# A change to a kernel

A Trainium2 kernel in Tile for eight cores. Each change is traced through the code before it is run; then its result is given, and at the end why.

## The inputs

From the reference program:

~~~python
kernel_name = 'mk_flamingo_gated_d1_seqx_r4_7e94e8'
~~~

The reference program's inputs, by name, type and shape, before any split over the cores:

~~~text
x: bfloat16 [4, 512, 512]
ctx_1024: bfloat16 [4, 512, 256]
g_xattn: bfloat16 [1]
g_ffn: bfloat16 [1]
L0_xattn_Wq: bfloat16 [128, 256]
L0_xattn_bq: bfloat16 [128]
L0_xattn_Wk: bfloat16 [128, 256]
L0_xattn_bk: bfloat16 [128]
L0_ffn_gate_w: bfloat16 [1408, 512]
L0_ffn_up_w: bfloat16 [1408, 512]
L0_ffn_down_w: bfloat16 [512, 1408]
L0_ffn_gate_s: bfloat16 [1408]
L0_ffn_up_s: bfloat16 [1408]
L0_ffn_down_s: bfloat16 [512]
~~~

## The kernel

This version passes the check below.

~~~python
from concourse import mybir
import concourse.bass as bass
from concourse.masks import make_identity
from concourse.libnrt import (PhysicalAddress, get_dma_mask_from_physical,
                              logical_to_physical_core_id)
BF = mybir.dt.bfloat16
F32 = mybir.dt.float32
ALU = mybir.AluOpType
ACT = mybir.ActivationFunctionType
AX = mybir.AxisListType
GROUPS = [list(range(8))]
NI = 11
def input_shard_spec():
    return {
        "x": (("core_a", "core_b"), "hbm", None),
        "ctx_1024": (("core_a", "core_b"), None, None),
    }
def kernel(tc, ins, outs):
    nc = tc.nc
    with tc.sbuf_pool(name="const", bufs=1) as cp, tc.sbuf_pool(name="work", bufs=3) as wp, \
            tc.psum_pool(name="px", bufs=3) as pxp, tc.psum_pool(name="pa", bufs=2) as pa, \
            tc.psum_pool(name="pb", bufs=3) as pb:
        with tc.manual_schedule():
            body(tc, nc, ins, outs, cp, wp, pxp, pa, pb)
def body(tc, nc, ins, outs, cp, wp, pxp, pa, pb):
    x, ctx = ins["x"], ins["ctx_1024"]
    gw, uw, dw = ins["L0_ffn_gate_w"], ins["L0_ffn_up_w"], ins["L0_ffn_down_w"]
    out = outs[0][:, :, :].rearrange("b (h t p) d -> p (b h) t d", h=2, t=2, p=128)
    V, A, T, G = nc.vector, nc.scalar, nc.tensor, nc.gpsimd
    ctxT = cp.tile([128, 2, 512], BF, name="ctxT")
    gT = cp.tile([128, 4, 1408], BF, name="gT")
    uT = cp.tile([128, 4, 1408], BF, name="uT")
    dT = cp.tile([128, NI, 512], BF, name="dT")
    dT2 = cp.tile([128, NI, 512], BF, name="dT2")
    wqk = cp.tile([128, 2, 256], BF, name="wqk")
    xs = cp.tile([128, 2, 512], BF, name="xs")
    recv = cp.tile([128, 3, 8, 512], BF, name="recv")
    mine = cp.tile([128, 2, 512], BF, name="mine")
    wz = cp.tile([128, 512], BF, name="wz")
    tiny = cp.tile([128, 8], F32, name="tiny")
    xr = x[0].rearrange("(t p) d -> p t d", p=128)
    G.dma_start(out=wqk[:, 1, :], in_=ins["L0_xattn_Wk"][:, :])
    nc.sync.dma_start(out=xs[:, 0, :], in_=xr[:, 0, :])
    A.dma_start(out=wqk[:, 0, :], in_=ins["L0_xattn_Wq"][:, :])
    nc.sync.dma_start_transpose(out=ctxT[:], in_=ctx[0])
    gxb = cp.tile([128, 1], BF, name="gxb")
    A.dma_start(out=gxb[:], in_=ins["g_xattn"][:].partition_broadcast(128))
    nc.sync.dma_start(out=xs[:, 1, :], in_=xr[:, 1, :])
    nc.sync.dma_start_transpose(out=gT[:], in_=gw[:, :])
    for lo, hi in ((0, 640), (640, 1408)):
        nc.sync.dma_start_transpose(out=uT[:, :, lo:hi], in_=uw[lo:hi, :])
    for lo, hi in ((0, 384), (384, 512)):
        nc.sync.dma_start_transpose(out=dT[:, :, lo:hi], in_=dw[lo:hi, :])
    pid = nc.sync.partition_id()
    pid_a = A.partition_id()
    V.memset(wz[:], 0.0)
    V.memset(tiny[:], 0.0)
    V.memset(tiny[:, 4:5], -0.5)
    bqs = cp.tile([128, 1], F32, name="bqs")
    bks = cp.tile([128, 1], F32, name="bks")
    gxf = cp.tile([128, 2], F32, name="gxf")
    gurow = cp.tile([22, 128], BF, name="gurow")
    dsb = cp.tile([128, 512], BF, name="dsb")
    G.dma_start(out=bqs[:], in_=ins["L0_xattn_bq"][:].unsqueeze(1))
    G.dma_start(out=bks[:], in_=ins["L0_xattn_bk"][:].unsqueeze(1))
    ident = cp.tile([128, 128], BF, name="ident")
    make_identity(nc, ident[:])
    mh = cp.tile([128, 2], F32, name="mh")
    G.memset(mh[:], -0.5)
    A.activation(tiny[:, 1:2], tiny[:, 0:1], ACT.Exp)
    px0 = [pxp.tile([128, 512], F32, name="px", tag="px") for _ in range(2)]
    px1 = pxp.tile([128, 512], F32, name="px", tag="px")
    def spin(n):
        for _ in range(n):
            T.matmul(px0[1][:], wz[:, 0:128], wz[:], start=True, stop=True)
    spin(5)
    wT = cp.tile([128, 2, 2, 128], BF, name="wT")
    ptw = pb.tile([128, 2, 2, 128], BF, name="pbt", tag="pb")
    st1 = cp.tile([128, 2, 6], F32, name="st1")
    mv1 = cp.tile([128, 2, 2], F32, name="mv1")
    ve1 = cp.tile([128, 2], F32, name="ve1")
    z1 = cp.tile([128, 2], F32, name="z1")
    tg = cp.tile([128, 2], F32, name="tg")
    ln1 = cp.tile([128, 2, 512], BF, name="ln1")
    for i in range(2):
        for c in range(2):
            T.transpose(ptw[:, i, c, :], wqk[:, i, c * 128:(c + 1) * 128], ident[:])
    spin(1)
    V.bn_stats(st1[:, 0, :], xs[:, 0, :])
    def ln1stats(t):
        V.bn_aggr(mv1[:, t, :], st1[:, t, :])
        V.tensor_scalar(ve1[:, t:t + 1], mv1[:, t, 1:2], 1e-5, None, ALU.add)
        G.tensor_tensor(z1[:, t:t + 1], ve1[:, t:t + 1], mh[:, 0:1], ALU.pow)
    ln1stats(0)
    V.tensor_copy(wT[:], ptw[:])
    V.tensor_scalar(ln1[:, 0, :], xs[:, 0, :], mv1[:, 0, 0:1], z1[:, 0:1], ALU.subtract, ALU.mult)
    V.bn_stats(st1[:, 1, :], xs[:, 1, :])
    G.dma_start(out=gxf[:, 1:2], in_=ins["g_ffn"][:].partition_broadcast(128))
    G.dma_start(out=gurow[0:11, :], in_=ins["L0_ffn_gate_s"][:].rearrange("(j p) -> j p", p=128))
    G.dma_start(out=gurow[11:22, :], in_=ins["L0_ffn_up_s"][:].rearrange("(j p) -> j p", p=128))
    qT = cp.tile([128, 512], BF, name="qT")
    kT = cp.tile([128, 512], BF, name="kT")
    pq0 = pb.tile([128, 512], F32, name="pb", tag="pb")
    pk = [pa.tile([128, 512], F32, name="ps", tag="ps"), pb.tile([128, 512], F32, name="pb", tag="pb")]
    pq = pa.tile([128, 512], F32, name="ps", tag="ps")
    for h in range(2):
        for c in range(2):
            T.matmul(pk[h][:, 0:256], wT[:, 1, c, :], ctxT[:, c, h * 256:(h + 1) * 256],
                     start=(c == 0), stop=(c == 1))
    for c in range(2):
        T.matmul(pq0[:, 0:128], wT[:, 0, c, :], ctxT[:, c, 0:128], start=(c == 0), stop=(c == 1))
    for c in range(2):
        T.matmul(pq[:, 128:512], wT[:, 0, c, :], ctxT[:, c, 128:512], start=(c == 0), stop=(c == 1))
    for h in range(2):
        A.activation(kT[:, h * 256:(h + 1) * 256], pk[h][:, 0:256], ACT.Identity, bias=bks[:])
    A.activation(tg[:, 0:1], gxb[:], ACT.Tanh)
    V.tensor_scalar(qT[:, 0:128], pq0[:, 0:128], bqs[:], None, ALU.add)
    A.activation(qT[:, 128:512], pq[:, 128:512], ACT.Identity, bias=bqs[:])
    identg = cp.tile([128, 128], BF, name="identg")
    ln1stats(1)
    V.tensor_scalar(identg[:], ident[:], tg[:, 0:1], None, ALU.mult)
    G.tensor_scalar(ln1[:, 1, :], xs[:, 1, :], mv1[:, 1, 0:1], z1[:, 1:2], ALU.subtract, ALU.mult)
    G.dma_start(out=dsb[:], in_=ins["L0_ffn_down_s"][:].partition_broadcast(128))
    nm, sm, P, dg, ptp = {}, {}, {}, {}, {}
    pe = {0: px1, 3: px1}
    def energy(i):
        if i not in pe:
            pe[i] = pa.tile([128, 512], F32, name="ps", tag="ps")
        T.matmul(pe[i][:], qT[:, i * 128:(i + 1) * 128], kT[:], start=True, stop=True)
    def rowmax(i):
        nm[i] = cp.tile([128, 1], F32, name=f"nm{i}")
        V.reduce_max(nm[i][:], pe[i][:], AX.X, negate=True)
    def expo(i):
        P[i] = cp.tile([128, 512], BF, name=f"P{i}")
        sm[i] = cp.tile([128, 1], F32, name=f"sm{i}")
        A.activation(P[i][:], pe[i][:], ACT.Exp, bias=nm[i][:], accum_out=sm[i][:])
    def diag(*ii):
        rr = []
        for i in ii:
            dg[i] = cp.tile([128, 128], BF, name=f"dg{i}")
            r = cp.tile([128, 1], F32, name=f"r{i}")
            rr.append(r)
            V.reciprocal(r[:], sm[i][:])
        for i, r in zip(ii, rr):
            V.tensor_scalar(dg[i][:], identg[:], r[:], None, ALU.mult)
    PT = cp.tile([128, 4, 512], BF, name="PT")
    def ptrans(i):
        if i == 0:
            ptp[i] = pb.tile([128, 4, 128], F32, name="pb", tag="pb")
        else:
            ptp[i] = pa.tile([128, 4, 128], F32, name="ps", tag="ps")
        for j in range(4):
            T.matmul(ptp[i][:, j, :], P[i][:, j * 128:(j + 1) * 128], dg[i][:], start=True, stop=True)
    lnT = cp.tile([128, 4, 256], BF, name="lnT")
    def xm(t, lo, hi, dst):
        T.matmul(dst, ident[:], xs[:, t, lo:hi], start=True, stop=False)
        for j in range(4):
            T.matmul(dst, lnT[:, j, t * 128:(t + 1) * 128], PT[:, j, lo:hi], start=False, stop=(j == 3))
    xt0 = ((px0[0], 0, 384), (px0[1], 384, 512))
    def xm0(i):
        dst = px0[0][:, i * 128:(i + 1) * 128] if i < 3 else px0[1][:, 0:128]
        for j in range(4):
            T.matmul(dst, lnT[:, j, 0:128], PT[:, j, i * 128:(i + 1) * 128], start=False, stop=(i >= 2 and j == 3))
    def transpose4(src, t):
        p = pb.tile([128, 4, 128], BF, name="pbt", tag="pb")
        for j in range(4):
            T.transpose(p[:, j, :], src[:, t, j * 128:(j + 1) * 128], ident[:])
        return p
    gus = cp.tile([128, 22], F32, name="gus")
    energy(0)
    p0 = transpose4(ln1, 0)
    A.activation(lnT[:, :, 0:128], p0[:], ACT.Copy)
    energy(1)
    rowmax(0)
    energy(2)
    expo(0)
    rowmax(1)
    expo(1)
    rowmax(2)
    spin(3)
    expo(2)
    energy(3)
    rowmax(3)
    expo(3)
    for p, lo, hi in xt0:
        T.matmul(p[:, 0:hi - lo], ident[:], xs[:, 0, lo:hi], start=True, stop=False)
    diag(0, 1)
    diag(2)
    p1 = transpose4(ln1, 1)
    ptrans(0)
    ptrans(1)
    ptrans(2)
    A.activation(PT[:, :, 0:128], ptp[0][:], ACT.Copy)
    diag(3)
    V.tensor_copy(PT[:, :, 128:256], ptp[1][:])
    A.activation(PT[:, :, 256:384], ptp[2][:], ACT.Copy)
    pt3 = []
    for h in range(2):
        if h == 0:
            p = pb.tile([128, 2, 128], F32, name="pb", tag="pb")[:]
        else:
            p = px1[:, 0:256].rearrange("p (a b) -> p a b", a=2)
        pt3.append(p)
        for j in range(2):
            T.matmul(p[:, j, :], P[3][:, (2 * h + j) * 128:(2 * h + j + 1) * 128], dg[3][:], start=True, stop=True)
    xm0(0)
    xm0(1)
    xm0(2)
    V.tensor_copy(PT[:, 0:2, 384:512], pt3[0])
    A.activation(PT[:, 2:4, 384:512], pt3[1], ACT.Copy)
    A.activation(lnT[:, :, 128:256], p1[:], ACT.Copy)
    xm0(3)
    A.activation(tg[:, 1:2], gxf[:, 1:2], ACT.Tanh)
    A.activation(tiny[:, 3:4], tiny[:, 2:3], ACT.Silu)
    st2 = cp.tile([128, 2, 2, 6], F32, name="st2")
    mv2 = cp.tile([128, 2, 2], F32, name="mv2")
    z2 = cp.tile([128, 2], F32, name="z2")
    ln2 = cp.tile([128, 2, 512], BF, name="ln2")
    hT = cp.tile([128, 4, 256], BF, name="hT")
    def ln2first(t, src):
        V.bn_stats(st2[:, t, 0, :], src)
        V.tensor_scalar(st2[:, t, 0, 2:3], st2[:, t, 0, 2:3], 512 * 1e-5, None, ALU.add)
    def ln2last(t, src):
        V.bn_stats(st2[:, t, 1, :], src)
        V.bn_aggr(mv2[:, t, :], st2[:, t, :, :])
        G.tensor_tensor(z2[:, t:t + 1], mv2[:, t, 1:2], mh[:, 0:1], ALU.pow)
    ln2first(0, px0[0][:, 0:384])
    ln2last(0, px0[1][:, 0:128])
    nmean = cp.tile([128, 1], F32, name="nmean")
    V.tensor_scalar(nmean[:], mv2[:, 0, 0:1], -1.0, None, ALU.mult)
    V.tensor_scalar(ln2[:, 0, 0:384], px0[0][:, 0:384], mv2[:, 0, 0:1], None, ALU.subtract)
    A.activation(ln2[:, 0, 384:512], px0[1][:, 0:128], ACT.Identity, bias=nmean[:])
    pgs = pa.tile([128, 22], BF, name="ps", tag="ps")
    T.transpose(pgs[:], gurow[:], ident[0:22, 0:22])
    xm(1, 0, 256, px1[:, 0:256])
    xm(1, 256, 512, px1[:, 256:512])
    dz = cp.tile([128, 128], BF, name="dz")
    V.tensor_scalar(dz[:], ident[:], z2[:, 0:1], None, ALU.mult)
    ph = []
    for j in range(4):
        if j < 3:
            p = pb.tile([128, 128], F32, name="pb", tag="pb")
        else:
            p = pa.tile([128, 128], F32, name="ps", tag="ps")
        T.matmul(p[:], ln2[:, 0, j * 128:(j + 1) * 128], dz[:], start=True, stop=True)
        ph.append(p)
    for j in range(4):
        if j % 2 == 0:
            V.tensor_copy(hT[:, j, 0:128], ph[j][:])
        else:
            A.activation(hT[:, j, 0:128], ph[j][:], ACT.Copy)
    V.tensor_copy(gus[:, 0:11], pgs[:, 0:11])
    V.tensor_scalar(gus[:, 11:22], pgs[:, 11:22], tg[:, 1:2], None, ALU.mult)
    hd = cp.tile([128, NI, 256], BF, name="hd")
    def gateup(t, i):
        if i % 5 in (1, 3):
            pg = pa.tile([128, 2, 128], F32, name="ps", tag="ps")
        else:
            pg = pb.tile([128, 2, 128], F32, name="pb", tag="pb")
        sl = slice(t * 128, (t + 1) * 128)
        for a, w in enumerate((gT, uT)):
            for k in range(4):
                T.matmul(pg[:, a, :], w[:, k, i * 128:(i + 1) * 128], hT[:, k, sl],
                         start=(k == 0), stop=(k == 3))
        sg = wp.tile([128, 128], BF, name="sg")
        A.activation(sg[:], pg[:, 0, :], ACT.Silu, scale=gus[:, i:i + 1])
        V.scalar_tensor_tensor(hd[:, i, sl], pg[:, 1, :], gus[:, 11 + i:12 + i], sg[:], ALU.mult, ALU.mult)
    def down(t, lo, hi, w):
        po = pa.tile([128, 512], F32, name="ps", tag="ps")
        for i in range(NI):
            T.matmul(po[:, 0:hi - lo], hd[:, i, t * 128:(t + 1) * 128], w[:, i, lo:hi],
                     start=(i == 0), stop=(i == NI - 1))
        return po
    for i in range(NI):
        gateup(0, i)
        if i == 2:
            ln2first(1, px1[:, 0:256])
        if i == 4:
            ln2last(1, px1[:, 256:512])
        if i == 6:
            V.tensor_scalar(ln2[:, 1, 0:256], px1[:, 0:256], mv2[:, 1, 0:1], z2[:, 1:2], ALU.subtract, ALU.mult)
        if i == 7:
            V.tensor_scalar(ln2[:, 1, 256:512], px1[:, 256:512], mv2[:, 1, 0:1], z2[:, 1:2], ALU.subtract, ALU.mult)
    nc.sync.dma_start_transpose(out=hT[:, :, 128:256], in_=ln2[:, 1, :])
    for i in range(6):
        G.tensor_tensor(dT2[:, i, :], dT[:, i, :], dsb[:], ALU.mult)
    G.tensor_copy(tiny[:, 5:6], hT[:, 0, 128:129])
    pieces = ((0, 0, 512), (1, 0, 256), (1, 256, 512))
    with tc.collective(replica_groups=GROUPS, shared_outs=[recv[:]], sems=3) as cc:
        for n, (t, lo, hi) in enumerate(pieces):
            if n == 0:
                f = wp.tile([128, 512], F32, name="f")
                for p, l2, h2 in xt0:
                    po = down(0, l2, h2, dT)
                    V.tensor_tensor(f[:, l2:h2], po[:, 0:h2 - l2], dsb[:, l2:h2], ALU.mult)
                    V.tensor_tensor(mine[:, 0, l2:h2], f[:, l2:h2], p[:, 0:h2 - l2], ALU.add)
                    if l2 == 0:
                        for i in range(6, 9):
                            V.tensor_tensor(dT2[:, i, :], dT[:, i, :], dsb[:], ALU.mult)
                for i in range(9, NI):
                    V.tensor_tensor(dT2[:, i, :], dT[:, i, :], dsb[:], ALU.mult)
            else:
                if n == 1:
                    for i in range(NI):
                        gateup(1, i)
                    x1 = cp.tile([128, 512], F32, name="x1")
                    A.activation(x1[:], px1[:], ACT.Copy)
                for a, b in (((lo, hi),) if n == 1 else ((lo, lo + 128), (lo + 128, hi))):
                    po = down(1, a, b, dT2)
                    V.tensor_tensor(mine[:, 1, a:b], po[:, 0:b - a], x1[:, a:b], ALU.add)
            for arm in tc.SwitchCoreId([mybir.EngineType.Pool], n=128):
                lg = arm.logical
                rank = lg % 8
                base = lg - rank
                p0 = logical_to_physical_core_id(base, arm.node_id_4)
                if rank == 0:
                    n_inc = 0
                    for rr in range(1, 8):
                        pr = logical_to_physical_core_id(base + rr, arm.node_id_4)
                        n_inc += bin(get_dma_mask_from_physical(pr, p0)).count("1")
                    cc.wait_entry_barrier(synchronizes=[])
                    cc.wait_inc(cc.sems[n], n_inc, acquire=[recv[:, n, :, 0:hi - lo]])
                else:
                    pa0 = PhysicalAddress.from_phys(p0, node_id=arm.node_id_4)
                    cc.remote_dma(recv[:, n, rank, 0:hi - lo], mine[:, t, lo:hi], remote_sem=cc.sems[n],
                                  pid=pa0.pnc, routing_id=pa0.rid,
                                  dma_engine_mask=get_dma_mask_from_physical(int(arm) % 128, p0))
    first = pid == 0
    first_a = pid_a == 0
    for n, (t, lo, hi) in enumerate(pieces):
        A.dma_start(out=out[:, 0, t, lo:hi], in_=mine[:, t, lo:hi], cond=first_a)
        nc.sync.dma_start(out=out[:, 1:8, t, lo:hi], in_=recv[:, n, 1:8, 0:hi - lo], cond=first)
~~~

## The check

Each version is built for the chip and then run in the instruction-level simulator with its race detector on. The run must end, and the outputs must be finite and agree with the reference within bounds. A version can fail by a data race, a semaphore race, a deadlock, NaN or inf, wrong values, a read of memory that it has not written, or a refusal by the build. The simulator fills memory that was never written with NaN and refuses most reads of bytes that still belong to an earlier tile. Tile gives a tile its slot at its first write; tiles of one tag take their slots in the order in which the code first writes them, while other ready work may be reordered; a deadlock over slots is found when the kernel is built.

## Change 1, to the kernel above

~~~diff
--- before.py
+++ after.py
@@ -18,7 +18,7 @@
 def kernel(tc, ins, outs):
     nc = tc.nc
     with tc.sbuf_pool(name="const", bufs=1) as cp, tc.sbuf_pool(name="work", bufs=3) as wp, \
-            tc.psum_pool(name="px", bufs=3) as pxp, tc.psum_pool(name="pa", bufs=2) as pa, \
+            tc.psum_pool(name="px", bufs=4) as pxp, tc.psum_pool(name="pa", bufs=1) as pa, \
             tc.psum_pool(name="pb", bufs=3) as pb:
         with tc.manual_schedule():
             body(tc, nc, ins, outs, cp, wp, pxp, pa, pb)
@@ -70,6 +70,7 @@
     A.activation(tiny[:, 1:2], tiny[:, 0:1], ACT.Exp)
     px0 = [pxp.tile([128, 512], F32, name="px", tag="px") for _ in range(2)]
     px1 = pxp.tile([128, 512], F32, name="px", tag="px")
+    px2 = pxp.tile([128, 512], F32, name="px", tag="px")
     def spin(n):
         for _ in range(n):
             T.matmul(px0[1][:], wz[:, 0:128], wz[:], start=True, stop=True)
@@ -102,7 +103,7 @@
     kT = cp.tile([128, 512], BF, name="kT")
     pq0 = pb.tile([128, 512], F32, name="pb", tag="pb")
     pk = [pa.tile([128, 512], F32, name="ps", tag="ps"), pb.tile([128, 512], F32, name="pb", tag="pb")]
-    pq = pa.tile([128, 512], F32, name="ps", tag="ps")
+    pq = px2
     for h in range(2):
         for c in range(2):
             T.matmul(pk[h][:, 0:256], wT[:, 1, c, :], ctxT[:, c, h * 256:(h + 1) * 256],
@@ -116,144 +117,165 @@
     A.activation(tg[:, 0:1], gxb[:], ACT.Tanh)
     V.tensor_scalar(qT[:, 0:128], pq0[:, 0:128], bqs[:], None, ALU.add)
     A.activation(qT[:, 128:512], pq[:, 128:512], ACT.Identity, bias=bqs[:])
-    identg = cp.tile([128, 128], BF, name="identg")
     ln1stats(1)
-    V.tensor_scalar(identg[:], ident[:], tg[:, 0:1], None, ALU.mult)
+    ones = cp.tile([128, 128], BF, name="ones")
+    om = cp.tile([128, 128], BF, name="om")
+    lnT = cp.tile([128, 4, 258], BF, name="lnT")
+    G.memset(ones[:], 1.0)
+    G.memset(om[:], 1.0 / 512)
+    G.memset(lnT[:, :, 128:130], 1.0)
     G.tensor_scalar(ln1[:, 1, :], xs[:, 1, :], mv1[:, 1, 0:1], z1[:, 1:2], ALU.subtract, ALU.mult)
     G.dma_start(out=dsb[:], in_=ins["L0_ffn_down_s"][:].partition_broadcast(128))
-    nm, sm, P, dg, ptp = {}, {}, {}, {}, {}
-    pe = {0: px1, 3: px1}
+    nm, dgm, pe, et = {}, {}, {0: px1, 2: px2}, {0: px0[0], 1: px0[1]}
+    def transposes(src, t, p, j0, j1):
+        for j in range(j0, j1):
+            T.transpose(p[:, j - j0, :], src[:, t, j * 128:(j + 1) * 128], ident[:])
+        return p
     def energy(i):
-        if i not in pe:
+        if i == 1:
             pe[i] = pa.tile([128, 512], F32, name="ps", tag="ps")
+        elif i == 3:
+            pe[i] = pb.tile([128, 512], F32, name="pb", tag="pb")
         T.matmul(pe[i][:], qT[:, i * 128:(i + 1) * 128], kT[:], start=True, stop=True)
     def rowmax(i):
         nm[i] = cp.tile([128, 1], F32, name=f"nm{i}")
         V.reduce_max(nm[i][:], pe[i][:], AX.X, negate=True)
+    def diag(i):
+        dgm[i] = cp.tile([128, 128], BF, name=f"dgm{i}")
+        if i % 2 == 0:
+            A.activation(dgm[i][:], ident[:], ACT.Copy, scale=nm[i][:])
+        else:
+            V.tensor_scalar(dgm[i][:], ident[:], nm[i][:], None, ALU.mult)
+    def energyT(i):
+        if i >= 2:
+            et[i] = pb.tile([128, 512], F32, name="pb", tag="pb")
+        for j in range(4):
+            T.matmul(et[i][:, j * 128:(j + 1) * 128], kT[:, j * 128:(j + 1) * 128], qT[:, i * 128:(i + 1) * 128],
+                     start=True, stop=False)
+    def submax(i):
+        for j in range(4):
+            T.matmul(et[i][:, j * 128:(j + 1) * 128], ones[:], dgm[i][:], start=False, stop=True)
+    PT = cp.tile([128, 4, 512], BF, name="PT")
     def expo(i):
-        P[i] = cp.tile([128, 512], BF, name=f"P{i}")
-        sm[i] = cp.tile([128, 1], F32, name=f"sm{i}")
-        A.activation(P[i][:], pe[i][:], ACT.Exp, bias=nm[i][:], accum_out=sm[i][:])
-    def diag(*ii):
-        rr = []
-        for i in ii:
-            dg[i] = cp.tile([128, 128], BF, name=f"dg{i}")
-            r = cp.tile([128, 1], F32, name=f"r{i}")
-            rr.append(r)
-            V.reciprocal(r[:], sm[i][:])
-        for i, r in zip(ii, rr):
-            V.tensor_scalar(dg[i][:], identg[:], r[:], None, ALU.mult)
-    PT = cp.tile([128, 4, 512], BF, name="PT")
-    def ptrans(i):
-        if i == 0:
-            ptp[i] = pb.tile([128, 4, 128], F32, name="pb", tag="pb")
-        else:
-            ptp[i] = pa.tile([128, 4, 128], F32, name="ps", tag="ps")
+        A.activation(PT[:, :, i * 128:(i + 1) * 128], et[i][:].rearrange("p (j m) -> p j m", j=4), ACT.Exp)
+    x1T = cp.tile([128, 4, 256], BF, name="x1T")
+    sq = cp.tile([128, 4, 256], BF, name="sq")
+    rs = cp.tile([128, 4], F32, name="rs")
+    xc = cp.tile([128, 4, 256], BF, name="xc")
+    hT = cp.tile([128, 4, 256], BF, name="hT")
+    x1r = cp.tile([128, 2, 512], BF, name="x1r")
+    m2 = cp.tile([128, 2, 128], F32, name="m2")
+    va = cp.tile([128, 2, 128], F32, name="va")
+    z2 = cp.tile([128, 2, 128], F32, name="z2")
+    gus = cp.tile([128, 22], F32, name="gus")
+    mhw = cp.tile([128, 128], F32, name="mhw")
+    def xpos(i):
+        p = px1 if i < 2 else px2
+        return p, (i % 2) * 129
+    def xmT(i, t):
+        if t == 0:
+            p, c = xpos(i)
+            dst, rhs = p[:, c:c + 129], lnT[:, :, 0:129]
+        else:
+            dst, rhs = px0[1][:, i * 128:(i + 1) * 128], lnT[:, :, 130:258]
         for j in range(4):
-            T.matmul(ptp[i][:, j, :], P[i][:, j * 128:(j + 1) * 128], dg[i][:], start=True, stop=True)
-    lnT = cp.tile([128, 4, 256], BF, name="lnT")
-    def xm(t, lo, hi, dst):
-        T.matmul(dst, ident[:], xs[:, t, lo:hi], start=True, stop=False)
+            T.matmul(dst, PT[:, j, i * 128:(i + 1) * 128], rhs[:, j, :], start=(j == 0), stop=(j == 3))
+    def residual(i, t):
+        sl = slice(t * 128, (t + 1) * 128)
+        if t == 0:
+            p, c = xpos(i)
+            V.reciprocal(rs[:, i:i + 1], p[:, c + 128:c + 129])
+            src = p[:, c:c + 128]
+        else:
+            src = px0[1][:, i * 128:(i + 1) * 128]
+        V.scalar_tensor_tensor(x1T[:, i, sl], src, rs[:, i:i + 1], xTp[:, i, sl], ALU.mult, ALU.add)
+        if t == 0:
+            V.tensor_tensor(sq[:, i, sl], x1T[:, i, sl], x1T[:, i, sl], ALU.mult)
+    def sums(i, t):
+        sl = slice(t * 128, (t + 1) * 128)
+        T.matmul(px0[0][:, t * 256:t * 256 + 128], om[:], x1T[:, i, sl], start=(i == 0), stop=(i == 3))
+        T.matmul(px0[0][:, t * 256 + 128:t * 256 + 256], om[:], sq[:, i, sl], start=(i == 0), stop=(i == 3))
+    def rstd(t):
+        mean, msq = px0[0][:, t * 256:t * 256 + 128], px0[0][:, t * 256 + 128:t * 256 + 256]
+        A.activation(m2[:, t, :], mean, ACT.Square) if t == 1 else \
+            V.tensor_copy(m2[:, t, :], mean)
+        if t == 0:
+            V.scalar_tensor_tensor(va[:, t, :], mean, -1.0, m2[:, t, :], ALU.mult, ALU.mult)
+            V.tensor_tensor(va[:, t, :], va[:, t, :], msq, ALU.add)
+        else:
+            V.tensor_tensor(va[:, t, :], msq, m2[:, t, :], ALU.subtract)
+        V.tensor_scalar(va[:, t, :], va[:, t, :], 0.0, 1e-5, ALU.max, ALU.add)
+        G.tensor_tensor(z2[:, t, :], va[:, t, :], mhw[:], ALU.pow)
+    def centre(t, j0, j1):
+        mean = px0[0][:, t * 256:t * 256 + 128]
+        sl = slice(t * 128, (t + 1) * 128)
+        V.tensor_tensor(xc[:, j0:j1, sl], x1T[:, j0:j1, sl],
+                        mean.unsqueeze(1).broadcast_to([128, j1 - j0, 128]), ALU.subtract)
+    def scale(t, j, eng):
+        sl = slice(t * 128, (t + 1) * 128)
+        eng.tensor_tensor(hT[:, j, sl], xc[:, j, sl], z2[:, t, :], ALU.mult)
+    G.memset(mhw[:], -0.5)
+    energy(0)
+    p0 = transposes(ln1, 0, pb.tile([128, 4, 128], BF, name="pbt", tag="pb"), 0, 4)
+    A.activation(lnT[:, :, 0:128], p0[:], ACT.Copy, scale=tg[:, 0:1])
+    energy(1)
+    energy(2)
+    energy(3)
+    rowmax(0)
+    diag(0)
+    rowmax(1)
+    diag(1)
+    energyT(0)
+    energyT(1)
+    energyT(2)
+    submax(0)
+    expo(0)
+    rowmax(2)
+    energyT(3)
+    xTp = pa.tile([128, 4, 256], BF, name="pst", tag="ps")
+    for t in range(2):
         for j in range(4):
-            T.matmul(dst, lnT[:, j, t * 128:(t + 1) * 128], PT[:, j, lo:hi], start=False, stop=(j == 3))
-    xt0 = ((px0[0], 0, 384), (px0[1], 384, 512))
-    def xm0(i):
-        dst = px0[0][:, i * 128:(i + 1) * 128] if i < 3 else px0[1][:, 0:128]
-        for j in range(4):
-            T.matmul(dst, lnT[:, j, 0:128], PT[:, j, i * 128:(i + 1) * 128], start=False, stop=(i >= 2 and j == 3))
-    def transpose4(src, t):
-        p = pb.tile([128, 4, 128], BF, name="pbt", tag="pb")
-        for j in range(4):
-            T.transpose(p[:, j, :], src[:, t, j * 128:(j + 1) * 128], ident[:])
-        return p
-    gus = cp.tile([128, 22], F32, name="gus")
-    energy(0)
-    p0 = transpose4(ln1, 0)
-    A.activation(lnT[:, :, 0:128], p0[:], ACT.Copy)
-    energy(1)
-    rowmax(0)
-    energy(2)
-    expo(0)
-    rowmax(1)
+            T.transpose(xTp[:, j, t * 128:(t + 1) * 128], xs[:, t, j * 128:(j + 1) * 128], ident[:])
+    submax(1)
+    diag(2)
     expo(1)
-    rowmax(2)
-    spin(3)
+    rowmax(3)
+    diag(3)
+    xmT(0, 0)
+    submax(2)
     expo(2)
-    energy(3)
-    rowmax(3)
+    submax(3)
+    p1a = transposes(ln1, 1, px1[:, 384:512].bitcast(BF).rearrange("p (a b) -> p a b", a=2), 0, 2)
+    p1b = transposes(ln1, 1, px2[:, 384:512].bitcast(BF).rearrange("p (a b) -> p a b", a=2), 2, 4)
     expo(3)
-    for p, lo, hi in xt0:
-        T.matmul(p[:, 0:hi - lo], ident[:], xs[:, 0, lo:hi], start=True, stop=False)
-    diag(0, 1)
-    diag(2)
-    p1 = transpose4(ln1, 1)
-    ptrans(0)
-    ptrans(1)
-    ptrans(2)
-    A.activation(PT[:, :, 0:128], ptp[0][:], ACT.Copy)
-    diag(3)
-    V.tensor_copy(PT[:, :, 128:256], ptp[1][:])
-    A.activation(PT[:, :, 256:384], ptp[2][:], ACT.Copy)
-    pt3 = []
-    for h in range(2):
-        if h == 0:
-            p = pb.tile([128, 2, 128], F32, name="pb", tag="pb")[:]
-        else:
-            p = px1[:, 0:256].rearrange("p (a b) -> p a b", a=2)
-        pt3.append(p)
-        for j in range(2):
-            T.matmul(p[:, j, :], P[3][:, (2 * h + j) * 128:(2 * h + j + 1) * 128], dg[3][:], start=True, stop=True)
-    xm0(0)
-    xm0(1)
-    xm0(2)
-    V.tensor_copy(PT[:, 0:2, 384:512], pt3[0])
-    A.activation(PT[:, 2:4, 384:512], pt3[1], ACT.Copy)
-    A.activation(lnT[:, :, 128:256], p1[:], ACT.Copy)
-    xm0(3)
+    residual(0, 0)
+    xmT(1, 0)
+    residual(1, 0)
+    sums(0, 0)
+    A.activation(lnT[:, 0:2, 130:258], p1a, ACT.Copy, scale=tg[:, 0:1])
+    A.activation(lnT[:, 2:4, 130:258], p1b, ACT.Copy, scale=tg[:, 0:1])
+    xmT(2, 0)
+    residual(2, 0)
+    sums(1, 0)
+    xmT(3, 0)
+    residual(3, 0)
+    sums(2, 0)
+    sums(3, 0)
+    rstd(0)
+    centre(0, 0, 4)
+    for i in range(4):
+        xmT(i, 1)
+    pgs = px1[:, 260:272].bitcast(BF)[:, 0:22]
+    T.transpose(pgs, gurow[:], ident[0:22, 0:22])
     A.activation(tg[:, 1:2], gxf[:, 1:2], ACT.Tanh)
     A.activation(tiny[:, 3:4], tiny[:, 2:3], ACT.Silu)
-    st2 = cp.tile([128, 2, 2, 6], F32, name="st2")
-    mv2 = cp.tile([128, 2, 2], F32, name="mv2")
-    z2 = cp.tile([128, 2], F32, name="z2")
-    ln2 = cp.tile([128, 2, 512], BF, name="ln2")
-    hT = cp.tile([128, 4, 256], BF, name="hT")
-    def ln2first(t, src):
-        V.bn_stats(st2[:, t, 0, :], src)
-        V.tensor_scalar(st2[:, t, 0, 2:3], st2[:, t, 0, 2:3], 512 * 1e-5, None, ALU.add)
-    def ln2last(t, src):
-        V.bn_stats(st2[:, t, 1, :], src)
-        V.bn_aggr(mv2[:, t, :], st2[:, t, :, :])
-        G.tensor_tensor(z2[:, t:t + 1], mv2[:, t, 1:2], mh[:, 0:1], ALU.pow)
-    ln2first(0, px0[0][:, 0:384])
-    ln2last(0, px0[1][:, 0:128])
-    nmean = cp.tile([128, 1], F32, name="nmean")
-    V.tensor_scalar(nmean[:], mv2[:, 0, 0:1], -1.0, None, ALU.mult)
-    V.tensor_scalar(ln2[:, 0, 0:384], px0[0][:, 0:384], mv2[:, 0, 0:1], None, ALU.subtract)
-    A.activation(ln2[:, 0, 384:512], px0[1][:, 0:128], ACT.Identity, bias=nmean[:])
-    pgs = pa.tile([128, 22], BF, name="ps", tag="ps")
-    T.transpose(pgs[:], gurow[:], ident[0:22, 0:22])
-    xm(1, 0, 256, px1[:, 0:256])
-    xm(1, 256, 512, px1[:, 256:512])
-    dz = cp.tile([128, 128], BF, name="dz")
-    V.tensor_scalar(dz[:], ident[:], z2[:, 0:1], None, ALU.mult)
-    ph = []
+    A.activation(gus[:], pgs, ACT.Copy)
+    G.tensor_scalar(gus[:, 11:22], gus[:, 11:22], tg[:, 1:2], None, ALU.mult)
     for j in range(4):
-        if j < 3:
-            p = pb.tile([128, 128], F32, name="pb", tag="pb")
-        else:
-            p = pa.tile([128, 128], F32, name="ps", tag="ps")
-        T.matmul(p[:], ln2[:, 0, j * 128:(j + 1) * 128], dz[:], start=True, stop=True)
-        ph.append(p)
-    for j in range(4):
-        if j % 2 == 0:
-            V.tensor_copy(hT[:, j, 0:128], ph[j][:])
-        else:
-            A.activation(hT[:, j, 0:128], ph[j][:], ACT.Copy)
-    V.tensor_copy(gus[:, 0:11], pgs[:, 0:11])
-    V.tensor_scalar(gus[:, 11:22], pgs[:, 11:22], tg[:, 1:2], None, ALU.mult)
+        scale(0, j, V)
     hd = cp.tile([128, NI, 256], BF, name="hd")
     def gateup(t, i):
-        if i % 5 in (1, 3):
+        if i % 4 == 3:
             pg = pa.tile([128, 2, 128], F32, name="ps", tag="ps")
         else:
             pg = pb.tile([128, 2, 128], F32, name="pb", tag="pb")
@@ -265,68 +287,86 @@
         sg = wp.tile([128, 128], BF, name="sg")
         A.activation(sg[:], pg[:, 0, :], ACT.Silu, scale=gus[:, i:i + 1])
         V.scalar_tensor_tensor(hd[:, i, sl], pg[:, 1, :], gus[:, 11 + i:12 + i], sg[:], ALU.mult, ALU.mult)
-    def down(t, lo, hi, w):
-        po = pa.tile([128, 512], F32, name="ps", tag="ps")
+    def down(t, lo, hi, w, po):
         for i in range(NI):
             T.matmul(po[:, 0:hi - lo], hd[:, i, t * 128:(t + 1) * 128], w[:, i, lo:hi],
                      start=(i == 0), stop=(i == NI - 1))
         return po
     for i in range(NI):
         gateup(0, i)
-        if i == 2:
-            ln2first(1, px1[:, 0:256])
-        if i == 4:
-            ln2last(1, px1[:, 256:512])
-        if i == 6:
-            V.tensor_scalar(ln2[:, 1, 0:256], px1[:, 0:256], mv2[:, 1, 0:1], z2[:, 1:2], ALU.subtract, ALU.mult)
+        if i == 0:
+            for j in range(4):
+                residual(j, 1)
+            G.tensor_tensor(sq[:, :, 128:256], x1T[:, :, 128:256], x1T[:, :, 128:256], ALU.mult)
         if i == 7:
-            V.tensor_scalar(ln2[:, 1, 256:512], px1[:, 256:512], mv2[:, 1, 0:1], z2[:, 1:2], ALU.subtract, ALU.mult)
-    nc.sync.dma_start_transpose(out=hT[:, :, 128:256], in_=ln2[:, 1, :])
-    for i in range(6):
+            for j in range(4):
+                sums(j, 1)
+            rstd(1)
+            centre(1, 0, 4)
+        if i == 9:
+            for j in range(4):
+                scale(1, j, V)
+    for j in range(4):
+        nc.sync.dma_start_transpose(out=x1r[:, :, j * 128:(j + 1) * 128], in_=x1T[:, j, :])
+    for i in range(7):
         G.tensor_tensor(dT2[:, i, :], dT[:, i, :], dsb[:], ALU.mult)
-    G.tensor_copy(tiny[:, 5:6], hT[:, 0, 128:129])
+    A.activation(recv[:, 0, 0, 0:4], x1r[:, 1, 0:512:128], ACT.Copy)
+    pid_g = G.partition_id()
     pieces = ((0, 0, 512), (1, 0, 256), (1, 256, 512))
-    with tc.collective(replica_groups=GROUPS, shared_outs=[recv[:]], sems=3) as cc:
+    subs = (((0, 1, 8),), ((1, 1, 4), (2, 4, 6), (3, 6, 8)), ((4, 1, 4), (5, 4, 6), (6, 6, 8)))
+    with tc.collective(replica_groups=GROUPS, shared_outs=[recv[:]], sems=9) as cc:
         for n, (t, lo, hi) in enumerate(pieces):
             if n == 0:
                 f = wp.tile([128, 512], F32, name="f")
-                for p, l2, h2 in xt0:
-                    po = down(0, l2, h2, dT)
+                pos = [pa.tile([128, 512], F32, name="ps", tag="ps"), pb.tile([128, 512], F32, name="pb", tag="pb")]
+                for po, l2, h2 in ((pos[0], 0, 384), (pos[1], 384, 512)):
+                    down(0, l2, h2, dT, po)
+                    if l2 == 0:
+                        for i in range(7, NI):
+                            V.tensor_tensor(dT2[:, i, :], dT[:, i, :], dsb[:], ALU.mult)
                     V.tensor_tensor(f[:, l2:h2], po[:, 0:h2 - l2], dsb[:, l2:h2], ALU.mult)
-                    V.tensor_tensor(mine[:, 0, l2:h2], f[:, l2:h2], p[:, 0:h2 - l2], ALU.add)
-                    if l2 == 0:
-                        for i in range(6, 9):
-                            V.tensor_tensor(dT2[:, i, :], dT[:, i, :], dsb[:], ALU.mult)
-                for i in range(9, NI):
-                    V.tensor_tensor(dT2[:, i, :], dT[:, i, :], dsb[:], ALU.mult)
+                    V.tensor_tensor(mine[:, 0, l2:h2], f[:, l2:h2], x1r[:, 0, l2:h2], ALU.add)
             else:
                 if n == 1:
                     for i in range(NI):
                         gateup(1, i)
-                    x1 = cp.tile([128, 512], F32, name="x1")
-                    A.activation(x1[:], px1[:], ACT.Copy)
                 for a, b in (((lo, hi),) if n == 1 else ((lo, lo + 128), (lo + 128, hi))):
-                    po = down(1, a, b, dT2)
-                    V.tensor_tensor(mine[:, 1, a:b], po[:, 0:b - a], x1[:, a:b], ALU.add)
+                    if a == 0:
+                        po = pa.tile([128, 512], F32, name="ps", tag="ps")
+                    else:
+                        po = pb.tile([128, 512], F32, name="pb", tag="pb")
+                    down(1, a, b, dT2, po)
+                    V.tensor_tensor(mine[:, 1, a:b], po[:, 0:b - a], x1r[:, 1, a:b], ALU.add)
             for arm in tc.SwitchCoreId([mybir.EngineType.Pool], n=128):
                 lg = arm.logical
                 rank = lg % 8
                 base = lg - rank
                 p0 = logical_to_physical_core_id(base, arm.node_id_4)
                 if rank == 0:
-                    n_inc = 0
-                    for rr in range(1, 8):
-                        pr = logical_to_physical_core_id(base + rr, arm.node_id_4)
-                        n_inc += bin(get_dma_mask_from_physical(pr, p0)).count("1")
                     cc.wait_entry_barrier(synchronizes=[])
-                    cc.wait_inc(cc.sems[n], n_inc, acquire=[recv[:, n, :, 0:hi - lo]])
+                    for q, r0, r1 in subs[n]:
+                        n_inc = 0
+                        for rr in range(r0, r1):
+                            pr = logical_to_physical_core_id(base + rr, arm.node_id_4)
+                            n_inc += bin(get_dma_mask_from_physical(pr, p0)).count("1")
+                        cc.wait_inc(cc.sems[q], n_inc, acquire=[recv[:, n, r0:r1, 0:hi - lo]])
                 else:
                     pa0 = PhysicalAddress.from_phys(p0, node_id=arm.node_id_4)
-                    cc.remote_dma(recv[:, n, rank, 0:hi - lo], mine[:, t, lo:hi], remote_sem=cc.sems[n],
+                    q = [q for q, r0, r1 in subs[n] if r0 <= rank < r1][0]
+                    mask = get_dma_mask_from_physical(int(arm) % 128, p0)
+                    done = cc.sems[7 if bin(mask).count("1") == 16 else 8]
+                    cc.remote_dma(recv[:, n, rank, 0:hi - lo], mine[:, t, lo:hi], remote_sem=cc.sems[q],
                                   pid=pa0.pnc, routing_id=pa0.rid,
-                                  dma_engine_mask=get_dma_mask_from_physical(int(arm) % 128, p0))
+                                  dma_engine_mask=mask, local_sem=done)
+                    cc.wait_inc(done, bin(mask).count("1"), acquire_for_writing=[mine[:, t, lo:hi]],
+                                block_collective=(n == 2))
     first = pid == 0
     first_a = pid_a == 0
+    first_g = pid_g == 0
     for n, (t, lo, hi) in enumerate(pieces):
-        A.dma_start(out=out[:, 0, t, lo:hi], in_=mine[:, t, lo:hi], cond=first_a)
-        nc.sync.dma_start(out=out[:, 1:8, t, lo:hi], in_=recv[:, n, 1:8, 0:hi - lo], cond=first)
+        eng, c = (G, first_g) if n == 2 else (A, first_a)
+        eng.dma_start(out=out[:, 0, t, lo:hi], in_=mine[:, t, lo:hi], cond=c)
+    for n, (t, lo, hi) in enumerate(pieces):
+        for q, r0, r1 in subs[n]:
+            eng, c = (A, first_a) if (r0, r1) == (4, 6) else (nc.sync, first)
+            eng.dma_start(out=out[:, r0:r1, t, lo:hi], in_=recv[:, n, r0:r1, 0:hi - lo], cond=c)
~~~

### Trace

1. Hunks in the diff's order.
   - Pools: `px` 3→4 banks, `pa` 2→1, `pb` 3. The total stays at 8.
   - `px2` is added and `pq = px2`.
   - `identg`, `P`, `dg` and `ptrans` go. `ones`, `om`, `dgm`, `energyT`, `submax` and a 258-column `lnT` come, and softmax is built transposed in `et[i]`.
   - `xmT`, `residual`, `sums`, `rstd`, `centre` and `scale` replace bn_stats LN2. They use px1, px2, px0[0], px0[1] and the `pa` tile `xTp`.
   - `gateup` uses `pa` when i % 4 == 3. `down` takes its bank as an argument.
   - `x1r` is filled by four DMA transposes of `x1T`.
   - The collective goes from 3 to 9 semaphores, with sub-waits, `local_sem=done` and a local wait.
   - Output DMAs are split over A, sync and G.

2. Slots. `ps` first writes run pk[0], pe[1], `xTp`, gateup(0,3), gateup(0,7), pos[0], and so on. Could the single bank cycle? pk[0] is freed by the kT activation and pe[1] by `rowmax(1)`, which is written before `xTp`. `xTp` is last read by `residual(3, 1)`, issued at i == 0, before gateup(0,3) is written. No cycle appears. `pb` runs ptw, pk[1], pq0, p0, pe[3], et[2], et[3], gateup. Each fourth tile waits on a reader written earlier: p0 on the wT copy, pe[3] on the kT activation, et[2] on the qT copy, et[3] on the lnT copy. This closes.

3. Reuse of px banks. px1 holds energy 0 until `rowmax(0)`, then xmT(0,0) at columns 0:129, xmT(1,0) at 129:258, p1a at 384:512 and pgs at 260:272. px2 is similar. Do p1a's transposes break an open sum? xmT(0,0) runs j = 0..3 with no other write in between, and xmT(1,0) begins with a start of its own. p1a clears bits but leaves data. This holds.

4. Written-before-read. `lnT[:, :, 128:130]` is set to 1.0, and `rhs[:, j, :]` for t = 0 is 0:129, so column 128 gives the softmax denominator. Columns 0:128 and 130:258 come from activations with `scale=tg`. Rows of `rs` are written at t = 0 and read at t = 1. `mhw`, `om` and `ones` are memset earlier. No unwritten read is found.

5. Maths of `submax`. `ones.T @ dgm[i]` adds nm[n] to every key row of query n. bf16 rounding of nm is common to numerator and denominator, so it cancels. The intended result is right, provided the add really accumulates.

6. Does it accumulate? `energyT` runs j = 0..3 on `et[i][:, j * 128:(j + 1) * 128]` with `start=True, stop=False`. All four ranges lie in one 2 KiB bank: 4 × 128 × 4 = 2048 bytes.
   - j = 0 sets the bits of columns 0:128.
   - j = 1 starts again. By the Trainium skill's PSUM page, a starting matmul clears the bits of the whole bank on the quadrants it writes, whichever columns it touches. Columns 0:128 keep their data with bits clear.
   - j = 2 and j = 3 do the same. After j = 3 only columns 384:512 have bits set.

7. `submax(i)` then runs `T.matmul(et[i][:, j * 128:(j + 1) * 128], ones[:], dgm[i][:], start=False, stop=True)`. For j = 0, 1 and 2 the bit is clear, so the score is overwritten by nm. For j = 3 the bit is set and the sum e + nm is formed. `expo(i)` therefore writes exp(nm) for keys 0..383 and exp(e − max) for keys 384..511. The attention weights lose three quarters of their scores. The values are finite, because nm is a negated score maximum. This holds for i = 0..3 on every schedule, since TensorE keeps its issue order.

8. `sums` has the same shape. At i = 0 the mean matmul into `px0[0][:, 0:128]` starts, then the square matmul into 128:256 starts in the same bank and clears the mean's bits. At i = 1 the mean matmul has `start=False` on clear bits and overwrites chunk 0. The squares keep their bits and add all four chunks. The mean is left with chunks 1..3. The t = 1 pass repeats this at 256:512; the t = 0 data there is retained.

9. `residual` operands: `src` is px1, px2 or px0[1], all PSUM. `xTp[:, i, sl]` is a tile of `pa`, also PSUM. `V.scalar_tensor_tensor(x1T[:, i, sl], src, rs[:, i:i + 1], xTp[:, i, sl], ALU.mult, ALU.add)` thus has two PSUM tensor inputs. The PSUM page states that VectorE may take one, and that a second is read as zeros without an error. On the chip x would then be missing from x1T. Whether the builder refuses this pair is not visible. `rstd` first writes SBUF `m2`, the mean at t = 0 and its square at t = 1, and so has one PSUM input. `centre` also has one.

10. Transposes into `px1[:, 384:512].bitcast(BF)`: 128 words become 256 bf16 values, viewed as [2,128]. Unit step and even runs keep the elements in place. `pgs` takes 12 words, 24 halves, sliced to 22, which is even. Both are legal. The PSUM reads go to ScalarE; the later `G.tensor_scalar` works on `gus` in SBUF.

11. `x1r`: `x1T[:, j, :]` is [128,256] and its transpose fills `[:, :, j*128:(j+1)*128]`, two row blocks of 128. Every j is written before the `mine` additions. All four transposes are on sync, one stream after the gT, uT and dT transposes.

12. Semaphores. Piece 0 uses sem 0 for ranks 1..7. Piece 1 uses 1, 2 and 3, and piece 2 uses 4, 5 and 6, for ranks 1–3, 4–5 and 6–7. `n_inc` sums the masks of the same rank ranges, and the sender picks q by the same ranges. `done` is 7 or 8 by mask width, and each sender waits after each DMA, so the three uses of one semaphore do not overlap. Rank 0 issues no remote DMA and has no local wait. Outputs cover ranks 1:8, then 1:4, 4:6 and 6:8, matching the acquired ranges. This closes on the printed lines.

13. The write `recv[:, 0, 0, 0:4]` hits rank slot 0, which no sender targets and no output reads.

14. Ranking. Step 7 is certain under the bank-wide clear and reaches the output through PT, x1T and x1r; step 8 adds a wrong LN2 mean. Step 9 would also give finite wrong values, with a build refusal possible instead. Slots, semaphores and initialisation closed. If the written-bits were tracked only over the addressed columns, steps 7 and 8 would vanish, which leaves some room for a pass. The forecast is finite wrong values, first in the softmax weights.

Verdict before the run: it gives wrong values (chance of passing: 36 in 100).

### Result

The version was refused by the build.

~~~text
AssertionError: scalar_tensor_tensor: in0 and in1 cannot both be in PSUM; an instruction reads at most one non-scalar input from PSUM (copy one to SBUF first)
~~~

## Trying a fix

Step 9 found it: in `residual`, in0 is `src` in px1, px2 or px0[1], and in1 is `xTp` in `pa`. An SBUF copy must supply in1. Steps 7 and 8 name the starts that clear open sums; each sum must close before its bank's next start.

~~~diff
--- before.py
+++ after.py
@@ -147,5 +147,5 @@
         else:
             V.tensor_scalar(dgm[i][:], ident[:], nm[i][:], None, ALU.mult)
-    def energyT(i):
+    def submax(i):
         if i >= 2:
             et[i] = pb.tile([128, 512], F32, name="pb", tag="pb")
@@ -153,6 +153,4 @@
             T.matmul(et[i][:, j * 128:(j + 1) * 128], kT[:, j * 128:(j + 1) * 128], qT[:, i * 128:(i + 1) * 128],
                      start=True, stop=False)
-    def submax(i):
-        for j in range(4):
             T.matmul(et[i][:, j * 128:(j + 1) * 128], ones[:], dgm[i][:], start=False, stop=True)
     PT = cp.tile([128, 4, 512], BF, name="PT")
@@ -189,5 +187,5 @@
         else:
             src = px0[1][:, i * 128:(i + 1) * 128]
-        V.scalar_tensor_tensor(x1T[:, i, sl], src, rs[:, i:i + 1], xTp[:, i, sl], ALU.mult, ALU.add)
+        V.scalar_tensor_tensor(x1T[:, i, sl], src, rs[:, i:i + 1], xT[:, i, sl], ALU.mult, ALU.add)
         if t == 0:
             V.tensor_tensor(sq[:, i, sl], x1T[:, i, sl], x1T[:, i, sl], ALU.mult)
@@ -195,5 +193,7 @@
         sl = slice(t * 128, (t + 1) * 128)
         T.matmul(px0[0][:, t * 256:t * 256 + 128], om[:], x1T[:, i, sl], start=(i == 0), stop=(i == 3))
-        T.matmul(px0[0][:, t * 256 + 128:t * 256 + 256], om[:], sq[:, i, sl], start=(i == 0), stop=(i == 3))
+        if i == 3:
+            for k in range(4):
+                T.matmul(px0[0][:, t * 256 + 128:t * 256 + 256], om[:], sq[:, k, sl], start=(k == 0), stop=(k == 3))
     def rstd(t):
         mean, msq = px0[0][:, t * 256:t * 256 + 128], px0[0][:, t * 256 + 128:t * 256 + 256]
@@ -226,15 +226,13 @@
     rowmax(1)
     diag(1)
-    energyT(0)
-    energyT(1)
-    energyT(2)
     submax(0)
     expo(0)
     rowmax(2)
-    energyT(3)
     xTp = pa.tile([128, 4, 256], BF, name="pst", tag="ps")
     for t in range(2):
         for j in range(4):
             T.transpose(xTp[:, j, t * 128:(t + 1) * 128], xs[:, t, j * 128:(j + 1) * 128], ident[:])
+    xT = cp.tile([128, 4, 256], BF, name="xT")
+    V.tensor_copy(xT[:], xTp[:])
     submax(1)
     diag(2)
~~~

`residual` keeps one PSUM input. Each score block takes its negated maximum before the next start, and the mean closes before the squares start, so both sums hold whichever columns a start clears. The copy adds 2 KiB per partition in SBUF and frees `xTp` earlier. The refusal hid everything built later: the nine-semaphore collective, the conditional output DMAs and the bf16 tolerance remain untested. Those weigh most, with a pass somewhat more likely than not. Chance of passing: 64 in 100.

The patched version passed the check.

The run confirms that the build accepts the patched version and its outputs agree; it was not run on a chip. The SBUF copy cures the refused pair. The regrouped matmuls of `submax` and `sums` were never tested alone, so no run proves that they were needed. They change the issue order: in each `et[i]` only the j == 0 scores are now issued ahead of the first matmul that needs `dgm[i]`, and the squares of chunks 0 to 2 wait for i == 3.

## Why change 1 failed

The deciding rule is that a VectorE instruction reads at most one non-scalar input from PSUM; the builder's message and the Trainium skill's PSUM page both give it. The `[P, 1]` scalar `rs` is exempt. Before the change, `xm` and the loop over `xt0` added x by a TensorE matmul with `ident` and `xs`, so the sum formed inside PSUM and each VectorE reader had only that one PSUM input.

The trace in hindsight. Step 9 found the exact pair but left its outcome open: "Whether the builder refuses this pair is not visible." Step 14 then ranked it below steps 7 and 8. The ranking was wrong: a refusal while building precedes any value. Step 14 also saw "some room for a pass" if steps 7 and 8 vanished, which does not follow: by its own words the pair of step 9 would still give wrong values or a refusal. The printed change gave a hint, since `rstd(0)` copies the mean into SBUF `m2` before combining it with `mean`.

Steps 6 to 8 recount correctly under the bank-wide clear, but no run shows their effect: the failing version never became a program, and the patched version changed those matmuls together with the copy.

Step 2's order for the `ps` tag was sound but moot. Step 12 reads the sender's wait as ordering: "each sender waits after each DMA". By default `wait_inc` holds no engine; only the n == 2 call, with `block_collective=True`, runs as a Pool wait. The three uses of `done` can therefore overlap, which played no part in this refusal.

To carry over. When a change moves a VectorE operand into a PSUM tile, list the pool of every tensor input of each instruction that reads it; two non-scalar PSUM inputs are refused at build, ahead of any fault in the values.
